# A change to a kernel

A Trainium2 kernel in raw Bass. Each change is traced through the code before it is run; then its result is given, and at the end why.

## The inputs

From the reference program:

~~~python
kernel_name = 'mk_metaformer_d1_conv_nhwc1024_r4_0f139f'
~~~

The reference program's inputs, by name, type and shape:

~~~text
x: float32 [8, 16, 16, 256]
L0_conv_Wq: float32 [256, 256]
L0_conv_bq: float32 [256]
L0_conv_Wk: float32 [256, 256]
L0_conv_bk: float32 [256]
L0_conv_Wv: float32 [256, 256]
L0_conv_bv: float32 [256]
L0_conv_Wo: float32 [256, 256]
L0_conv_bo: float32 [256]
L0_conv_sigma: float32 [1]
L0_ffn_wg: float32 [256, 8]
L0_ffn_w1: float32 [8, 256, 1024]
L0_ffn_w2: float32 [8, 1024, 256]
~~~

## The kernel

This version passes the check below. Parts that the changes do not touch are left out, as marked.

~~~python
import numpy as np
from contextlib import ExitStack
import concourse.bass as bass
from concourse import mybir
B, HH, WW, D = 8, 16, 16, 256
TB = HH * WW
N = B * TB
P = 128
DC = D // P
NT = N // P
E, F = 8, 1024
CAP = N // E
FC = F // P
EPS_C, EPS_T = 1e-6, 1e-5
COL_TOK, COL_GATE, COL_NMR, COL_RSTD = D, D + 1, D + 2, D + 3
RW = D + 4
VW = D + E
# ... lines 18 to 24 stand in the diff
    k = np.arange(P)
    kk = np.arange(TB)
    same_row = (p[:, None] // WW) == (k[None, :] // WW)
    dist_row = np.where(same_row, (p[:, None] % WW - k[None, :] % WW) ** 2, 0)
    same_col = (p[:, None] % WW) == (kk[None, :] % WW)
    dist_col = [np.where(same_col, ((t * P + p[:, None]) // WW - kk[None, :] // WW) ** 2, 0) for t in range(TB // P)]
    upper = k[:, None] <= k[None, :]
# ... lines 32 to 34 left out
    token = (np.arange(NT)[None, :] * P + p[:, None]).astype(np.int32)
    return np.ascontiguousarray(table), ident, np.ascontiguousarray(token)
TABLE_W = 3 * P + 3 * TB + 2 * E
def wait_apart(eng, sem, value, passed):
    wait(eng, sem, value)
    eng.sem_inc(passed, 1)
def wait(eng, sem, value):
    if isinstance(value, int) and value <= 0:
        return
    eng.wait_ge(sem, value)
class Chain:
    def __init__(self, eng, sem, start, steps):
        self.eng, self.sem, self.start, self.steps, self.n = eng, sem, start, steps, 0
# ... lines 48 to 50 left out
    def done(self, instruction=None):
        if instruction is not None:
# ... lines 53 to 56 left out
def build(nc, x, Wq, bq, Wk, bk, Wv, bv, Wo, bo, sigma, wg, w1, w2, tables_in, eye, tokens, slots, out):
    f32, f32r, f16, bf16, i32, u32 = mybir.dt.float32, mybir.dt.float32r, mybir.dt.float16, mybir.dt.bfloat16, mybir.dt.int32, mybir.dt.uint32
    ALU, ACT, AX = mybir.AluOpType, mybir.ActivationFunctionType, mybir.AxisListType
    ctx = ExitStack()
    with ctx:
        def sb(name, shape, dt=f32):
            return ctx.enter_context(nc.sbuf_tensor(name, shape, dt))
        def bank(name):
            return ctx.enter_context(nc.psum_tensor(name, [P, 512], f32))
        def sem(name):
            return ctx.enter_context(nc.semaphore(name))
# ... lines 68 to 73 left out
        token = sb("token", [P, NT], i32)
        upper = sb("upper", [P, P], bf16)
        ones = sb("ones", [P, P], bf16)
        w1_in_sb, w2_in_sb = sb("w1_in_sb", [P, DC, F]), sb("w2_in_sb", [P, FC, D])
        wq_sb, wk_sb, wv_sb, wo_sb = (w2_in_sb[:, DC * n:DC * (n + 1), :] for n in range(4))
# ... lines 79 to 81 left out
        bo_sb = sb("bo_sb", [P, D])
# ... lines 83 to 86 left out
        a_high, a_low = (sb(f"a_{n}", [P, DC, D], f32r) for n in ("high", "low"))
        woT = sb("woT", [P, DC, D])
        m_high, m_low = (sb(f"m_{n}", [P, DC, MW], f32r) for n in ("high", "low"))
# ... lines 90 to 92 left out
        obias = sb("obias", [P, D])
        scrap = sb("scrap", [P, 1])
        minus_half = sb("minus_half", [P, NT])
        sl_sb = sb("sl", [P, NT * RW])
        sl = sl_sb[:, :].rearrange("p (t r) -> p t r", t=NT)
        x_sb = sl_sb[:, 0:NT * D].rearrange("p (t d) -> p t d", t=NT)
# ... lines 99 to 101 left out
        xn = sb("xn", [P, 2, D])
        xb = [sb(f"xb{j}", [P, 2, D]) for j in range(2)]
        xT_high, xT_low = ([sb(f"xT_{n}{j}", [P, DC, TB], f32r) for j in range(2)] for n in ("high", "low"))
        qT_high, qT_low = (sb(f"qT_{n}", [P, DC, TB], f32r) for n in ("high", "low"))
        v_sb = [sb(f"v_sb{j}", [P, 2, VW]) for j in range(2)]
        x_logit = sb("x_logit", [P, 2, E])
        pre_logit = [sb(f"pre_logit{j}", [P, 2, E]) for j in range(2)]
        s_row, s_col = sb("s_row", [P, 2, P]), sb("s_col", [P, 2, TB])
        top, ntop = sb("top", [P, 2, 2]), sb("ntop", [P, 2, 2])
        e_row, e_col = sb("e_row", [P, 2, P]), sb("e_col", [P, 2, TB])
        esum, einv = sb("esum", [P, 4]), sb("einv", [P, 4])
# ... lines 113 to 118 stand in the diff
        ranked, rmax = sb("ranked", [P, 2, E]), sb("rmax", [P, 2])
        chosen = sb("chosen", [P, 2, E], bf16)
        both = sb("both", [P, E], bf16)
        before = [sb(f"before{j}", [P, E], bf16) for j in range(2)]
        gsum = sb("gsum", [P, 2])
        counted, loc, over, place_of = sb("counted", [P, 2, E]), sb("loc", [P, 2]), sb("over", [P, 2]), sb("place_of", [P, 2])
        slot = [sb(f"slot{j}", [P, 2], i32) for j in range(2)]
        empty = sb("empty", [P, RW])
        xs = [sb(f"xs{j}", [P, 2, D]) for j in range(2)]
        xg_high, xg_low = ([sb(f"xg_{n}{j}", [P, DC, CAP], f32r) for j in range(2)] for n in ("high", "low"))
        w1_high, w1_low = ([sb(f"w1_{n}{j}", [P, DC, F], f32r) for j in range(2)] for n in ("high", "low"))
        w2_high, w2_low = ([sb(f"w2_{n}{j}", [P, FC, D], f32r) for j in range(2)] for n in ("high", "low"))
        h_high, h_low = ([sb(f"h_{n}{j}", [P, FC, CAP], f32r) for j in range(2)] for n in ("high", "low"))
        y = [sb(f"y{j}", [P, 2, D]) for j in range(2)]
        goal = [sb(f"goal{j}", [P, 2], i32) for j in range(2)]
# ... lines 134 to 138 left out
        ps_xT, ps_q, ps_s, ps_pT = (halves(b[:, :]) for b in (bank_xT, bank_q, bank_s, bank_pT))
        ps_v, ps_o = two_banks("banks_v"), two_banks("banks_o")
        ps_count = bank_pT[:, 0:2 * E].rearrange("p (a b) -> p a b", a=2)
        ps_wgsum, ps_qbias, ps_obias = bank_pT[:, 0:E], bank_pT[:, E:E + DC], ps_o[:, 1, 0:D]
        ps_ow, ps_wo_wgc = ps_o[:, 0, 0:E], ps_o[:, 0, E:E + DC * E].rearrange("p (a b) -> p a b", a=DC)
        ps_h = [ps_xT, ps_q, ps_s, halves(ps_v[:, 0, :])]
        ps_y = [halves(ps_v[:, 1, :]), ps_pT]
        ps_gT = [halves(ps_o[:, j, :]) for j in range(2)]
        ps_y_last = [ps_gT[0][:, 0, :], ps_y[1][:, 1, :]]
        const_in, eye_in, weights_in, wv_in, small_in, wg_in, token_in = (sem(n) for n in (
            "const_in", "eye_in", "weights_in", "wv_in", "small_in", "wg_in", "token_in"))
        bq_in, rows_in = sem("bq_in"), sem("rows_in")
        x_in = [sem(f"x_in{j}") for j in range(len(X_GROUPS))]
        w1_in, w2_in = sem("w1_in"), sem("w2_in")
        w1_high_ready, w1_split, w2_high_ready, w2_split = (sem(n) for n in ("w1_high_ready", "w1_split", "w2_high_ready", "w2_split"))
        row_free, y_free = sem("row_free"), sem("y_free")
        slots_in = [sem(f"slots_in{j}") for j in range(2)]
        x2_stored = [sem(f"x2_stored{j}") for j in range(2)]
        row_sent = [sem(f"row_sent{j}") for j in range(2)]
        y_sent = [sem(f"y_sent{j}") for j in range(2)]
        slots_empty, empty_ready = sem("slots_empty"), sem("empty_ready")
        tables = sem("tables")
        setup_step = sem("setup_step")
        fold_a, fold_wo, fold_m = sem("fold_a"), sem("fold_wo"), sem("fold_m")
        qbias_made, wgsum_made, wo_wgc_made, obias_made = (sem(n) for n in ("qbias_made", "wgsum_made", "wo_wgc_made", "obias_made"))
        a_high_ready, a_ready, wo_ready, m_high_ready, m_ready, b_ready = (sem(n) for n in (
            "a_high_ready", "a_ready", "wo_ready", "m_high_ready", "m_ready", "b_ready"))
        wgc_ready, wo_wgc_ready, qbias_ready = sem("wgc_ready"), sem("wo_wgc_ready"), sem("qbias_ready")
        var_ready, rstd_ready, nmr_ready, std_ready = (sem(n) for n in ("var_ready", "rstd_ready", "nmr_ready", "std_ready"))
        xn_ready, xb_ready = sem("xn_ready"), sem("xb_ready")
        xT_made, xT_high_ready, xT_ready = sem("xT_made"), sem("xT_high_ready"), sem("xT_ready")
        q_made, q_high_ready, q_ready = sem("q_made"), sem("q_high_ready"), sem("q_ready")
# ... lines 171 to 175 left out
        o_made, x2_ready = sem("o_made"), sem("x2_ready")
        var2_ready, rstd2_ready = sem("var2_ready"), sem("rstd2_ready")
        shifted_ready, lexp_ready = sem("shifted_ready"), sem("lexp_ready")
        chosen_ready, count_made, count_read, slot_ready = (sem(n) for n in ("chosen_ready", "count_made", "count_read", "slot_ready"))
        token_ready = sem("token_ready")
        max_step = sem("max_step")
        attn_step, norm_step, place_step = sem("attn_step"), sem("norm_step"), sem("place_step")
        xs_ready, gT_made, gT_ready = sem("xs_ready"), sem("gT_made"), sem("gT_ready")
        xg_split, h_made, h_high_ready, h_split = sem("xg_split"), sem("h_made"), sem("h_high_ready"), sem("h_split")
# ... lines 185 to 190 left out
        out_view = out_rows.rearrange("(t p) d -> p t d", p=P)
        slots_view = slots.rearrange("(t p) r -> p t r", p=P)
        w1_view = w1.rearrange("e (c p) f -> e p c f", p=P)
        w2_view = w2.rearrange("e (c p) d -> e p c d", p=P)
        def matrix(w):
            return w.rearrange("(c p) d -> p c d", p=P)
        def pairs(eng, first, last, body):
            assert (last - first) % 2 == 1
            with eng.Fori(0, (last - first + 1) // 2) as turn:
                for step in range(2):
                    n = first + step
                    body(turn + n // 2, n % 2)
        def peeled(n, body, **how):
# ... lines 204 to 209 stand in the diff
            pairs(eng, 2, B - 3, body)
            peeled(B - 2, body, last_but_one=True)
            peeled(B - 1, body, last_but_one=True, last=True)
        @block.sync
        def _(sp):
# ... lines 215 to 222 stand in the diff
                sp.dma_start(wg_sb[:, :, :], wg.rearrange("(c p) e -> p c e", p=P)).then_inc(wg_in, 16)
                sp.dma_start(wv_sb, matrix(Wv)).then_inc(wv_in, 16)
                for columns, b in ((bv_sb, bv), (bo_cols, bo)):
                    sp.dma_start(columns[:, :], b.rearrange("(c p) -> p c", p=P)).then_inc(small_in, 16)
            sp.dma_start(table[:, :], tables_in).then_inc(const_in, 16)
            sp.dma_start(w1_in_sb[:, :, :], w1_view[0]).then_inc(w1_in, 16)
            for g in range(2, len(X_GROUPS)):
                load_x(g)
            sp.dma_start(token[:, :], tokens).then_inc(token_in, 16)
            sp.sem_inc(row_free, 4)
            sp.wait_ge(xT_made, 1)
            sp.wait_ge(empty_ready, 1)
            sp.dma_start(slots_view, empty[:, None, :].to_broadcast([P, NT, RW])).then_inc(slots_empty, 16)
            sp.wait_ge(m_ready, 1)
# ... lines 237 to 243 stand in the diff
                sp.sem_inc(row_free, 1)
            peeled(0, store_x2)
            sp.wait_ge(w1_split, 1)
            sp.dma_start(w1_in_sb[:, :, :], w1_view[1]).then_inc(w1_in, 16)
            pairs(sp, 1, B - 2, store_x2)
            peeled(B - 1, store_x2)
            def load_slots(k, j):
                wait(sp, slots_in[j], 16 * k)
                sp.dma_start(sl[:, bass.ds(4 * k + 2 * j, 2), :], slots_view[:, bass.ds(4 * k + 2 * j, 2), :]).then_inc(slots_in[j], 16)
            peeled(0, load_slots)
            peeled(1, load_slots)
# ... lines 255 to 259 left out
            sp.sem_inc(y_free, 2)
            def load_weights(k, j, w1_too=True):
# ... lines 262 to 268 left out
                sp.sem_inc(y_free, 1)
# ... lines 270 to 275 left out
        def _(pool):
            nc.gpsimd.memset(empty[:, :], 0.0).then_inc(token_ready, 1)
            pool.wait_ge(token_ready, 1)
            nc.gpsimd.memset(empty[:, COL_TOK:COL_TOK + 1].bitcast(i32), NOWHERE).then_inc(empty_ready, 1)
            nc.gpsimd.dma_start(sigma_sb[:, :], sigma[None, :].to_broadcast([P, 1])).then_inc(rows_in, 16)
            nc.gpsimd.dma_start(bo_sb[:, :], bo[None, :].to_broadcast([P, D])).then_inc(rows_in, 16)
            def first_rstd(g):
                a, b = X_GROUPS[g]
                pool.wait_ge(var_ready, g + 1)
                nc.gpsimd.tensor_tensor(rstd[:, a:b], var_eps[:, a:b], minus_half[:, a:b], ALU.pow).then_inc(rstd_ready, 1)
                pool.wait_ge(rstd_ready, g + 1)
                nc.gpsimd.tensor_tensor(nmr[:, a:b], minus_mean[:, a:b], rstd[:, a:b], ALU.mult).then_inc(nmr_ready, 1)
                nc.gpsimd.tensor_tensor(std[:, a:b], var_eps[:, a:b], rstd[:, a:b], ALU.mult).then_inc(std_ready, 1)
            for g in range(2):
                first_rstd(g)
            pool.wait_ge(w1_high_ready, DC)
            nc.gpsimd.tensor_tensor(w1_low[0][:, :, :], w1_in_sb[:, :, :], w1_high[0][:, :, :].bitcast(f32), ALU.subtract).then_inc(w1_split, 1)
            for g in range(2, 5):
                first_rstd(g)
# ... lines 295 to 307 stand in the diff
                nc.gpsimd.tensor_tensor(xb[j][:, :, :], x_sb[:, bass.ds(4 * k + 2 * j, 2), :],
                                        obias[:, None, :].to_broadcast([P, 2, D]), ALU.add).then_inc(xb_ready, 1)
                if second and not first:
                    first_rstd(5)
                pool.wait_ge(x_logit_ready, 2 * k + j + 1)
                nc.gpsimd.tensor_tensor(pre_logit[j][:, :, :], x_logit[:, :, :], ow[:, None, :].to_broadcast([P, 2, E]), ALU.add).then_inc(pre_ready, 1)
                if not second:
# ... lines 315 to 317 left out
            def split_w2(n, j):
                for part in range(2):
                    pool.wait_ge(w2_high_ready, 2 * n + part + 1)
                    half = slice(part * FC // 2, (part + 1) * FC // 2)
                    step = nc.gpsimd.tensor_tensor(w2_low[j][:, half, :], w2_in_sb[:, half, :], w2_high[j][:, half, :].bitcast(f32), ALU.subtract)
                step.then_inc(w2_split, 1)
            sweep(pool, batch)
            for n in (B - 2, B - 1):
# ... lines 326 to 328 left out
            for j in range(2):
                pool.wait_ge(x2_stored[j], 16 * (B // 2))
            def scatter_y(k, j, last=False):
                for c in range(2):
                    if last or c == 0:
                        wait_apart(pool, y_ready[j], k + 1 + c, pool_passed)
                    nc.gpsimd.indirect_dma_start(
                        out_rows, bass.IndirectOffsetOnAxis(ap=goal[j][:, c:c + 1].bitcast(u32), axis=0),
                        y[j][:, c, :], None, bounds_check=N - 1, oob_is_err=False).then_inc(y_sent[j], 16)
# ... lines 338 to 340 left out
            pairs(pool, 0, E - 3, expert)
            peeled(E - 2, expert)
            peeled(E - 1, scatter_y, last=True)
        @block.tensor
        def _(pe):
            def product(out_ap, lhs, rhs, columns, rows):
# ... lines 347 to 357 stand in the diff
                i = 2 * k + j
                pe.wait_ge(xn_ready, i + 1)
                wait(pe, xT_ready, i)
                for t in range(2):
                    for c in range(DC):
                        step = nc.tensor.transpose(ps_xT[:, c, t * P:(t + 1) * P], xn[:, t, c * P:(c + 1) * P], ident)
# ... lines 364 to 392 stand in the diff
                pe.wait_ge(prob_ready, i + 1)
                wait(pe, pT_ready, i)
                pe.wait_ge(count_read, i + 1)
                for t in range(2):
                    for c in range(2):
                        step = nc.tensor.transpose(ps_pT[:, c, t * P:(t + 1) * P], prob[:, t, c * P:(c + 1) * P], ident)
                step.then_inc(pT_made, 1)
            def attention_out(k, j, t):
# ... lines 401 to 405 left out
                for c in range(2):
                    step = nc.tensor.matmul(ps_o[:, t, 0:VW], pT[:, c, t * P:(t + 1) * P], v_sb[j][:, c, :], start=c == 0, stop=c == 1)
# ... lines 408 to 416 left out
            def batch(k, j, first=False, second=False, last_but_one=False, last=False):
                if not last:
# ... lines 419 to 430 left out
                if not last and not first:
# ... lines 432 to 434 left out
                if not second:
# ... lines 436 to 438 left out
            def fold_values():
                pe.wait_ge(wo_ready, 1)
                pe.wait_ge(wv_in, 16)
                for d in range(DC):
                    product(ps_v[:, d, 0:D], wv_sb, woT, chunk[d], whole)
                for d in range(DC):
                    step = product(ps_wo_wgc[:, d, :], wo_sb, wgc, chunk[d], whole)
                step.then_inc(wo_wgc_made, 1)
            def fold_value_logits():
                pe.wait_ge(wo_wgc_ready, 1)
                for d in range(DC):
                    step = product(ps_v[:, d, D:VW], wv_sb, wo_wgc, chunk[d], whole)
# ... lines 451 to 458 left out
            def keep_warm(n):
                for _ in range(n):
                    nc.tensor.matmul(ps_xT[:, 0, 0:P], ones_wide[:, :], ones_wide[:, :], start=True, stop=True)
            pe.wait_ge(tables, 1)
            keep_warm(WARM_UP)
            pe.wait_ge(weights_in, 32)
            for d in range(DC):
                step = product(ps_q[:, d, :], wq_sb, wk_sb, chunk[d], whole)
# ... lines 467 to 473 left out
            for c in range(DC):
                for m in range(DC):
                    step = nc.tensor.transpose(ps_s[:, m, c * P:(c + 1) * P], wo_sb[:, c, m * P:(m + 1) * P], ident)
            step.then_inc(fold_wo, 1)
            pe.wait_ge(bq_in, 16)
            pe.wait_ge(wgc_ready, 1)
            for d in range(DC):
                step = product(ps_qbias[:, d:d + 1], wk_sb, bq_sb[:, :].unsqueeze(2), chunk[d], whole)
            step.then_inc(qbias_made, 1)
            pe.wait_ge(a_ready, 1)
            peeled(0, query)
            fold_values()
            sweep(pe, batch)
            keep_warm(WARM_LAST)
            peeled(B - 1, transpose_prob)
            keep_warm(WARM_LAST)
            peeled(B - 1, attention_out, t=0)
            peeled(B - 2, counts)
            peeled(B - 1, attention_out, t=1)
            peeled(B - 1, counts)
            def gather_T(k, j):
                e = 2 * k + j
                pe.wait_ge(xs_ready, e + 1)
                for t in range(2):
                    for c in range(DC):
                        step = nc.tensor.transpose(ps_gT[j][:, c, t * P:(t + 1) * P], xs[j][:, t, c * P:(c + 1) * P], ident)
                step.then_inc(gT_made, 1)
# ... lines 501 to 514 stand in the diff
                pe.wait_ge(w2_split, e + 1)
# ... lines 516 to 524 stand in the diff
                hidden(*((k, 1) if j == 0 else (k + 1, 0)))
                if two_on:
                    gather_T(k + 1, j)
                expert_out(k, j)
            keep_warm(WARM_BETWEEN)
            peeled(0, gather_T)
            peeled(1, gather_T)
# ... lines 532 to 535 left out
            peeled(E - 1, expert_out, last=True)
        @block.scalar
        def _(act):
            act.dma_start(wq_sb, matrix(Wq)).then_inc(weights_in, 16)
            act.dma_start(wo_sb, matrix(Wo)).then_inc(eye_in, 16)
            act.dma_start(ident_sb[:, :], eye).then_inc(eye_in, 16)
            def normalised_x(k, j):
                i = 2 * k + j
                wait(act, xT_made, i)
                for t in range(2):
                    r = 4 * k + 2 * j + t
                    step = nc.scalar.activation(xn[:, t, :], x_sb[:, bass.ds(r, 1), :], ACT.Identity,
                                                scale=rstd[:, bass.ds(r, 1)], bias=nmr[:, bass.ds(r, 1)])
                step.then_inc(xn_ready, 1)
            act.wait_ge(tables, 1)
            nc.scalar.activation(scrap[:, :], ones_wide[:, 0:1], ACT.Exp)
            act.wait_ge(nmr_ready, 1)
            peeled(0, normalised_x)
            def transposed_x(k, j):
                act.wait_ge(xT_made, 2 * k + j + 1)
                nc.scalar.activation(xT_high[j][:, :, :], ps_xT, ACT.Copy).then_inc(xT_high_ready, 1)
            def query(k, j):
                i = 2 * k + j
                act.wait_ge(q_made, i + 1)
                for d in range(DC):
                    step = nc.scalar.activation(qT_high[:, d, :], ps_q[:, d, :], ACT.Identity, bias=qbias[:, d:d + 1])
                step.then_inc(q_high_ready, 1)
# ... lines 563 to 566 left out
            def exponentials(k, j):
                for t in range(2):
                    act.wait_ge(top_ready, 2 * (2 * k + j) + t + 1)
                    nc.scalar.activation(e_col[:, t, :], s_col[:, t, :], ACT.Exp, bias=ntop[:, t, 0:1], accum_out=esum[:, t:t + 1])
                    step = nc.scalar.activation(e_row[:, t, :], s_row[:, t, :], ACT.Exp, bias=ntop[:, t, 1:2], accum_out=esum[:, 2 + t:3 + t])
                step.then_inc(e_ready, 1)
            def values(k, j):
                act.wait_ge(v_made, 2 * k + j + 1)
                wait(act, pre_ready, 2 * k + j)
                nc.scalar.activation(v_sb[j][:, :, :], ps_v[:, :, 0:VW], ACT.Copy).then_inc(v_ready, 1)
                for t in range(2):
                    step = nc.scalar.activation(x_logit[:, t, :], ps_v[:, t, VW:MW], ACT.Copy, scale=std[:, bass.ds(4 * k + 2 * j + t, 1)])
                step.then_inc(x_logit_ready, 1)
            def gate_exp(k, j):
                i = 2 * k + j
# ... lines 582 to 588 stand in the diff
                if not last:
                    transposed_x(*after(k, j))
                if not last_but_one and not first:
                    act.wait_ge(nmr_ready, 4 if second else len(X_GROUPS))
                    normalised_x(k + 1, j)
                if first:
                    values_high()
# ... lines 596 to 601 left out
                if not last:
                    query(*after(k, j))
                if not second:
                    gate_exp(k - 1, j)
                values(k, j)
            def split_w(high, loaded, raw, ready, n, j):
                act.wait_ge(loaded, 16 * (n + 1))
                parts = raw.shape[1] // 2
                for part in range(2):
                    half = slice(part * parts, (part + 1) * parts)
                    nc.scalar.activation(high[j][:, half, :], raw[:, half, :], ACT.Copy).then_inc(ready, 1)
            def split_w1(n, j):
                split_w(w1_high, w1_in, w1_in_sb, w1_high_ready, n, j)
            def split_w2(n, j):
                split_w(w2_high, w2_in, w2_in_sb, w2_high_ready, n, j)
            act.wait_ge(fold_a, 1)
            nc.scalar.activation(a_high[:, :, :], ps_q, ACT.Copy).then_inc(a_high_ready, 1)
            peeled(0, transposed_x)
            act.wait_ge(fold_wo, 1)
            nc.scalar.activation(woT[:, :, :], ps_s, ACT.Copy).then_inc(wo_ready, 1)
# ... lines 622 to 625 left out
            def values_high():
                act.wait_ge(wgc_ready, 1)
                nc.scalar.activation(m_high[:, :, VW:MW], wgc[:, :, :], ACT.Copy)
                act.wait_ge(fold_m, 1)
                nc.scalar.activation(m_high[:, :, 0:VW], ps_v[:, :, 0:VW], ACT.Copy).then_inc(m_high_ready, 1)
            split_w1(0, 0)
            sweep(act, batch)
            peeled(B - 1, transposed_prob)
            peeled(B - 2, gate_exp)
            peeled(B - 1, gate_exp)
            split_w2(0, 0)
            def gathered_T(k, j):
                act.wait_ge(gT_made, 2 * k + j + 1)
                nc.scalar.activation(xg_high[j][:, :, :], ps_gT[j], ACT.Copy).then_inc(gT_ready, 1)
            def hidden(k, j, w2_next=None):
                e = 2 * k + j
                for q in range(FC // 2):
                    act.wait_ge(h_made, (FC // 2) * e + q + 1)
                    nc.scalar.activation(h_high[j][:, 2 * q:2 * q + 2, :], ps_h[q], ACT.Relu).then_inc(h_high_ready, 1)
# ... lines 645 to 659 left out
        def _(dve):
            setup = Chain(dve, setup_step, 0, None)
            nc.vector.memset(ones_wide[:, :], 1.0).then_inc(tables, 1)
            dve.sem_inc(count_read, 2)
            nc.vector.memset(minus_half[:, :], -0.5)
# ... lines 665 to 668 left out
            def first_norm(g):
                a, b = X_GROUPS[g]
                dve.wait_ge(x_in[g], 16)
                for i in range(a, b):
                    setup.mark(nc.vector.bn_stats(stats[:, i, :], x_sb[:, i, :]))
# ... lines 674 to 678 left out
                nc.vector.tensor_scalar(var_eps[:, a:b], mean_var[:, a:b, 1], EPS_C, None, ALU.add).then_inc(var_ready, 1)
            def low_part(low, exact, high):
                return nc.vector.tensor_tensor(low, exact, high.bitcast(f32), ALU.subtract)
            def x_low(k, j):
                dve.wait_ge(xT_high_ready, 2 * k + j + 1)
                low_part(xT_low[j][:, :, :], ps_xT, xT_high[j][:, :, :]).then_inc(xT_ready, 1)
            def query_low(k, j):
                dve.wait_ge(q_high_ready, 2 * k + j + 1)
                for d in range(DC):
                    step = nc.vector.scalar_tensor_tensor(qT_low[:, d, :], ps_q[:, d, :], qbias[:, d:d + 1],
                                                          qT_high[:, d, :].bitcast(f32), ALU.add, ALU.subtract)
                step.then_inc(q_ready, 1)
# ... lines 691 to 696 left out
            def masks():
# ... lines 698 to 705 left out
                setup.done(nc.vector.reciprocal(decay[:, 1:2], decay[:, 0:1]))
                setup.done(nc.vector.tensor_scalar(decay[:, 0:1], decay[:, 1:2], -0.5, None, ALU.mult))
                setup.mark(nc.vector.scalar_tensor_tensor(mask_row[:, :], dist_row, decay[:, 0:1], mask_row[:, :], ALU.mult, ALU.add))
                setup.mark(nc.vector.scalar_tensor_tensor(mask_col[:, :], dist_col, decay[:, 0:1], mask_col[:, :], ALU.mult, ALU.add))
# ... lines 710 to 712 left out
            setup.done(nc.vector.scalar_tensor_tensor(wgc[:, :, :], ps_wgsum.unsqueeze(1).to_broadcast([P, DC, E]), -1.0 / D,
                                                      wg_sb[:, :, :], ALU.mult, ALU.add))
            dve.sem_inc(wgc_ready, 1)
            dve.wait_ge(a_high_ready, 1)
            low_part(a_low[:, :, :], ps_q, a_high[:, :, :]).then_inc(a_ready, 1)
# ... lines 718 to 726 left out
            def values_low():
                dve.wait_ge(m_high_ready, 1)
                low_part(m_low[:, :, VW:MW], wgc[:, :, :], m_high[:, :, VW:MW])
                low_part(m_low[:, :, 0:VW], ps_v[:, :, 0:VW], m_high[:, :, 0:VW]).then_inc(m_ready, 1)
            setup.done()
            def bias_rows():
                dve.wait_ge(obias_made, 1)
                setup.mark(nc.vector.tensor_copy(ow[:, :], ps_ow))
                nc.vector.tensor_tensor(obias[:, :], ps_obias, bo_sb[:, :], ALU.add).then_inc(b_ready, 1)
            def maxima(k, j, between=None):
                start = 4 * (2 * k + j)
                def column(t):
                    nc.vector.tensor_tensor_reduce(
                        out=s_col[:, t, :], in0=ps_s[:, t, :], in1=mask_col[:, t * TB:(t + 1) * TB], scale=1.0,
                        scalar=-3e38, op0=ALU.add, op1=ALU.max, accum_out=top[:, t, 0:1]).then_inc(max_step, 1)
                def own_row(t):
                    nc.vector.tensor_tensor_reduce(
                        out=s_row[:, t, :], in0=ps_s[:, t, t * P:(t + 1) * P], in1=mask_row[:, :], scale=1.0,
                        scalar=-3e38, op0=ALU.add, op1=ALU.max, accum_out=top[:, t, 1:2]).then_inc(max_step, 1)
# ... lines 746 to 757 left out
            def sums(k, j):
                i = 2 * k + j
                dve.wait_ge(e_ready, i + 1)
                nc.vector.reciprocal(einv[:, :], esum[:, :]).then_inc(attn_step, 1)
            def probabilities(k, j):
# ... lines 763 to 767 left out
                for t in range(2):
                    own = prob[:, t, t * P:(t + 1) * P]
                    dve.wait_ge(attn_step, 3 * i + 2 + t)
                    step = nc.vector.scalar_tensor_tensor(own, e_row[:, t, :], einv[:, 2 + t:3 + t], own, ALU.mult, ALU.add)
                step.then_inc(prob_ready, 1)
            def wide(a):
                return a.unsqueeze(2).to_broadcast([P, 2, E])
            def residual(k, j):
# ... lines 776 to 783 stand in the diff
                i = 2 * k + j
                start = 9 * i
# ... lines 786 to 796 stand in the diff
                for t in range(2):
                    nc.vector.bn_aggr(mean_var2[:, t, :], stats2[:, t, :]).then_inc(norm_step, 1)
                dve.wait_ge(norm_step, start + 6)
                nc.vector.tensor_reduce(rmax[:, :], ranked[:, :, :], axis=AX.X, op=ALU.max).then_inc(norm_step, 1)
                dve.wait_ge(norm_step, start + 8)
                nc.vector.tensor_scalar(var_eps2[:, :], mean_var2[:, :, 1], EPS_T, None, ALU.add).then_inc(var2_ready, 1)
                dve.wait_ge(norm_step, start + 9)
                nc.vector.tensor_tensor(chosen[:, :, :], rank, wide(rmax[:, :]), ALU.is_equal).then_inc(chosen_ready, 1)
            def place(k, j):
                i = 2 * k + j
                start = 7 * i
                dve.wait_ge(count_made, i + 1)
                nc.vector.tensor_tensor(counted[:, :, :], ps_count, chosen[:, :, :], ALU.mult).then_inc(count_read, 1)
                nc.vector.tensor_tensor(both[:, :], chosen[:, 0, :], chosen[:, 1, :], ALU.add).then_inc(place_step, 1)
# ... lines 811 to 817 stand in the diff
                nc.vector.scalar_tensor_tensor(place_of[:, :], rmax[:, :], -float(CAP), loc[:, :], ALU.mult, ALU.add).then_inc(place_step, 1)
                nc.vector.tensor_tensor(before[1 - j][:, :], before[j][:, :], both[:, :], ALU.add).then_inc(place_step, 1)
# ... lines 820 to 826 stand in the diff
                if not last:
                    x_low(*after(k, j))
                maxima(k, j, between=None if second else residual)
                if first:
                    values_low()
                if first:
                    first_norm(3)
                    first_norm(4)
                    query_low(*after(k, j))
                elif second:
                    first_norm(5)
                else:
                    choose(k - 1, j)
                sums(k, j)
                if not first and not last:
                    query_low(*after(k, j))
                probabilities(k, j)
                if first:
                    bias_rows()
                if not second:
                    place(k - 1, j)
                    finish_rows(k - 1, j)
                elif not first:
                    dve.wait_ge(token_in, 16)
            def gathered(k, j):
                e = 2 * k + j
                dve.wait_ge(slots_in[j], 16 * (k + 1))
                for t in range(2):
                    r = 4 * k + 2 * j + t
                    step = nc.vector.tensor_scalar(xs[j][:, t, :], sl[:, bass.ds(r, 1), 0:D], sl[:, bass.ds(r, 1), COL_RSTD:COL_RSTD + 1],
                                                   sl[:, bass.ds(r, 1), COL_NMR:COL_NMR + 1], ALU.mult, ALU.add)
                step.then_inc(xs_ready, 1)
            def output_rows(k, j, last=False):
                e = 2 * k + j
                dve.wait_ge(y_free, e + 1)
                nc.vector.tensor_copy(goal[j][:, :], sl[:, bass.ds(4 * k + 2 * j, 2), COL_TOK].bitcast(i32)).then_inc(goal_ready, 1)
                for t in range(2):
                    if last or t == 0:
                        dve.wait_ge(y_made, e + 1 + t)
                    r = 4 * k + 2 * j + t
                    step = nc.vector.scalar_tensor_tensor(y[j][:, t, :], ps_y_last[t] if last else ps_y[j][:, t, :], sl[:, bass.ds(r, 1), COL_GATE:COL_GATE + 1],
                                                          sl[:, bass.ds(r, 1), 0:D], ALU.mult, ALU.add)
                    if last or t == 1:
                        step.then_inc(y_ready[j], 1)
            def split_w1(n, j):
                for c in range(DC):
                    dve.wait_ge(w1_high_ready, DC * n + c + 1)
                    step = nc.vector.tensor_tensor(w1_low[j][:, c, :], w1_in_sb[:, c, :], w1_high[j][:, c, :].bitcast(f32), ALU.subtract)
                step.then_inc(w1_split, 1)
            def gathered_low(k, j):
                dve.wait_ge(gT_ready, 2 * k + j + 1)
                nc.vector.tensor_tensor(xg_low[j][:, :, :], ps_gT[j], xg_high[j][:, :, :].bitcast(f32), ALU.subtract).then_inc(xg_split, 1)
            def hidden_low(k, j):
                e = 2 * k + j
                for q in range(FC // 2):
                    dve.wait_ge(h_high_ready, (FC // 2) * e + q + 1)
                    nc.vector.scalar_tensor_tensor(h_low[j][:, 2 * q:2 * q + 2, :], ps_h[q], 0.0,
                                                   h_high[j][:, 2 * q:2 * q + 2, :].bitcast(f32), ALU.max, ALU.subtract).then_inc(h_split, 1)
            def expert(k, j, two_on=True):
                if two_on:
                    gathered(k + 1, j)
                hidden_low(*((k, 1) if j == 0 else (k + 1, 0)))
                if two_on:
                    gathered_low(k + 1, j)
                    split_w1(2 * k + j + 2, j)
                output_rows(k, j)
            sweep(dve, batch)
            for n in (B - 2, B - 1):
                for part in (residual, choose, place, finish_rows):
                    peeled(n, part)
            split_w1(1, 1)
            for n in range(2):
                peeled(n, gathered)
            for n in range(2):
                peeled(n, gathered_low)
            peeled(0, hidden_low)
            pairs(dve, 0, E - 3, expert)
            peeled(E - 2, expert, two_on=False)
            peeled(E - 1, output_rows, last=True)
_INS = ["x", "L0_conv_Wq", "L0_conv_bq", "L0_conv_Wk", "L0_conv_bk", "L0_conv_Wv", "L0_conv_bv", "L0_conv_Wo",
        "L0_conv_bo", "L0_conv_sigma", "L0_ffn_wg", "L0_ffn_w1", "L0_ffn_w2"]
def kernel(**inputs):
# ... lines 909 to 912 left out
    table, ident, token = shape_constants()
    for name, a in [(n, inputs[n]) for n in _INS] + [("tables", table), ("eye", ident), ("tokens", token)]:
# ... lines 915 to 917 left out
    slots = nc.dram_tensor("slots", [N, RW], mybir.dt.float32, kind="Internal").ap()
    out = nc.dram_tensor("out_0", [B, HH, WW, D], mybir.dt.float32, kind="ExternalOutput").ap()
    build(nc, *args, slots, out)
    r = run_bass_kernel_spmd(nc, [arrays], core_ids=[0])
    return r.results[0]["out_0"]
~~~

## The check

Each version is built for the chip and then run in the instruction-level simulator with its race detector on. The run must end, and the outputs must be finite and agree with the reference within bounds. A version can fail by a data race, a semaphore race, a deadlock, NaN or inf, wrong values, a read of memory that it has not written, or a refusal by the build. The simulator fills memory that was never written with NaN and refuses most reads of bytes that still belong to an earlier tile. The race detector takes semaphore waits and drains, with what follows from them, as order. Queue order serves between TensorE's matmuls and transposes, except in the row-tile case below; on another engine it does not order a compute instruction's write after an earlier compute instruction's read, whatever the distance. It also counts as data races, when nothing orders them, two engines on one PSUM bank and 32-partition quadrant, reads included; two matmuls from different row tiles of one tiling mode into one bank and quadrant; and two Pool instructions in which different Q7 cores both read or both write the same 16 partitions, the cores being counted from each operand's start partition. A wait on an engine's compute instruction covers its earlier compute instructions. Most reads of SBUF or PSUM bytes last written under another tensor's name are refused, padding included.

## Change 1, to the kernel above

~~~diff
--- before.py
+++ after.py
@@ -18,7 +18,7 @@
 MW = D + 2 * E
 NOWHERE = 2 * N
 X_GROUPS = ((0, 2), (2, 4), (4, 6), (6, 8), (8, 12), (12, NT))
-WARM_UP, WARM_LAST, WARM_BETWEEN = 13, 4, 32
+WARM_UP, WARM_LAST, WARM_BETWEEN = 10, 4, 26
 OFF = -1e30
 def shape_constants():
     p = np.arange(P)
@@ -113,6 +113,7 @@
         prob = sb("prob", [P, 2, TB])
         pT = sb("pT", [P, 2, TB])
         row = [sb(f"row{j}", [P, 2, RW]) for j in range(2)]
+        row_last = sb("row_last", [P, 2, RW])
         stats2, mean_var2 = sb("stats2", [P, 2, 6]), sb("mean_var2", [P, 2, 2])
         var_eps2 = sb("var_eps2", [P, 2])
         logit, lmax, shifted, lexp = sb("logit", [P, 2, E]), sb("lmax", [P, 2]), sb("shifted", [P, 2, E]), sb("lexp", [P, 2, E])
@@ -204,6 +205,8 @@
             body(n // 2, n % 2, **how)
         def after(k, j):
             return (k, 1) if j == 0 else (k + 1, 0)
+        def row_of(k, j):
+            return row_last if isinstance(k, int) and 2 * k + j == B - 1 else row[j]
         def sweep(eng, body):
             peeled(0, body, first=True, second=True)
             peeled(1, body, second=True)
@@ -215,8 +218,8 @@
             def load_x(g):
                 a, b = X_GROUPS[g]
                 sp.dma_start(x_sb[:, a:b, :], x_view[:, a:b, :]).then_inc(x_in[g], 16)
+            sp.dma_start(wk_sb, matrix(Wk)).then_inc(weights_in, 16)
             load_x(0)
-            sp.dma_start(wk_sb, matrix(Wk)).then_inc(weights_in, 16)
             load_x(1)
             with nc.allow_non_contiguous_dma(reason="bias columns of 128"):
                 sp.dma_start(bq_sb[:, :], bq.rearrange("(c p) -> p c", p=P)).then_inc(bq_in, 16)
@@ -237,7 +240,7 @@
             sp.dma_start(w2_in_sb[:, :, :], w2_view[0]).then_inc(w2_in, 16)
             def store_x2(k, j):
                 sp.wait_ge(x2_ready, 2 * k + j + 1)
-                sp.dma_start(out_view[:, bass.ds(4 * k + 2 * j, 2), :], row[j][:, :, 0:D]).then_inc(x2_stored[j], 16)
+                sp.dma_start(out_view[:, bass.ds(4 * k + 2 * j, 2), :], row_of(k, j)[:, :, 0:D]).then_inc(x2_stored[j], 16)
                 sp.wait_ge(x2_stored[j], 16 * (k + 1))
                 sp.sem_inc(row_free, 1)
                 sp.wait_ge(row_sent[j], 32 * (k + 1))
@@ -295,13 +298,13 @@
             pool.wait_ge(b_ready, 1)
             def rstd2(k, j):
                 pool.wait_ge(var2_ready, 2 * k + j + 1)
-                nc.gpsimd.tensor_tensor(row[j][:, :, COL_RSTD], var_eps2[:, :], minus_half[:, 0:2], ALU.pow).then_inc(rstd2_ready, 1)
+                nc.gpsimd.tensor_tensor(row_of(k, j)[:, :, COL_RSTD], var_eps2[:, :], minus_half[:, 0:2], ALU.pow).then_inc(rstd2_ready, 1)
             def scatter_rows(k, j):
                 wait_apart(pool, slot_ready, 2 * k + j + 1, pool_passed)
                 for t in range(2):
                     nc.gpsimd.indirect_dma_start(
                         slots, bass.IndirectOffsetOnAxis(ap=slot[j][:, t:t + 1].bitcast(u32), axis=0),
-                        row[j][:, t, :], None, bounds_check=N - 1, oob_is_err=False).then_inc(row_sent[j], 16)
+                        row_of(k, j)[:, t, :], None, bounds_check=N - 1, oob_is_err=False).then_inc(row_sent[j], 16)
             def batch(k, j, first=False, second=False, last_but_one=False, last=False):
                 if not second:
                     rstd2(k - 1, j)
@@ -347,11 +350,20 @@
                 for c in range(DC):
                     step = nc.tensor.matmul(out_ap, lhs[:, c, columns], rhs[:, c, rows], start=c == 0, stop=c == DC - 1)
                 return step
-            def three_passes(out_ap, stationary, moving, start, stop):
-                (a_h, a_l), (b_h, b_l) = stationary, moving
-                nc.tensor.matmul(out_ap, a_h, b_h, start=start, stop=False)
-                nc.tensor.matmul(out_ap, a_h, b_l, start=False, stop=False)
-                return nc.tensor.matmul(out_ap, a_l, b_h, start=False, stop=stop)
+            def three_passes(out_ap, stationary, moving, last="moving", before_last=None):
+                n = len(stationary)
+                for c in range(n):
+                    (a_h, a_l), (b_h, b_l) = stationary[c], moving[c]
+                    second = (a_h, b_l) if last == "stationary" else (a_l, b_h)
+                    nc.tensor.matmul(out_ap, a_h, b_h, start=c == 0, stop=False)
+                    nc.tensor.matmul(out_ap, *second, start=False, stop=False)
+                if before_last:
+                    before_last()
+                for c in range(n):
+                    (a_h, a_l), (b_h, b_l) = stationary[c], moving[c]
+                    third = (a_l, b_h) if last == "stationary" else (a_h, b_l)
+                    step = nc.tensor.matmul(out_ap, *third, start=False, stop=c == n - 1)
+                return step
             chunk = [slice(d * P, (d + 1) * P) for d in range(DC)]
             whole = slice(0, None)
             def transpose_x(k, j):
@@ -364,29 +376,28 @@
                 step.then_inc(xT_made, 1)
             def query(k, j):
                 i = 2 * k + j
-                pe.wait_ge(xT_ready, i + 1)
+                pe.wait_ge(xT_high_ready, i + 1)
                 wait(pe, q_ready, i)
                 for d in range(DC):
-                    for c in range(DC):
-                        step = three_passes(ps_q[:, d, :], (a_high[:, c, chunk[d]], a_low[:, c, chunk[d]]),
-                                            (xT_high[j][:, c, :], xT_low[j][:, c, :]), c == 0, c == DC - 1)
+                    step = three_passes(ps_q[:, d, :], [(a_high[:, c, chunk[d]], a_low[:, c, chunk[d]]) for c in range(DC)],
+                                        [(xT_high[j][:, c, :], xT_low[j][:, c, :]) for c in range(DC)],
+                                        before_last=(lambda: pe.wait_ge(xT_ready, i + 1)) if d == 0 else None)
                 step.then_inc(q_made, 1)
             def scores(k, j):
                 i = 2 * k + j
-                pe.wait_ge(q_ready, i + 1)
+                pe.wait_ge(q_high_ready, i + 1)
                 wait(pe, top_ready, 2 * i)
                 for t in range(2):
-                    for c in range(DC):
-                        step = three_passes(ps_s[:, t, :], (qT_high[:, c, chunk[t]], qT_low[:, c, chunk[t]]),
-                                            (xT_high[j][:, c, :], xT_low[j][:, c, :]), c == 0, c == DC - 1)
+                    step = three_passes(ps_s[:, t, :], [(qT_high[:, c, chunk[t]], qT_low[:, c, chunk[t]]) for c in range(DC)],
+                                        [(xT_high[j][:, c, :], xT_low[j][:, c, :]) for c in range(DC)], last="stationary",
+                                        before_last=(lambda: pe.wait_ge(q_ready, i + 1)) if t == 0 else None)
                 step.then_inc(s_made, 1)
             def values(k, j):
                 i = 2 * k + j
                 wait(pe, x_logit_ready, i)
                 for t in range(2):
-                    for c in range(DC):
-                        step = three_passes(ps_v[:, t, 0:MW], (xT_high[j][:, c, chunk[t]], xT_low[j][:, c, chunk[t]]),
-                                            (m_high[:, c, :], m_low[:, c, :]), c == 0, c == DC - 1)
+                    step = three_passes(ps_v[:, t, 0:MW], [(xT_high[j][:, c, chunk[t]], xT_low[j][:, c, chunk[t]]) for c in range(DC)],
+                                        [(m_high[:, c, :], m_low[:, c, :]) for c in range(DC)])
                 step.then_inc(v_made, 1)
             def transpose_prob(k, j):
                 i = 2 * k + j
@@ -501,14 +512,14 @@
             def hidden(k, j):
                 e = 2 * k + j
                 pe.wait_ge(w1_split, e + 1)
-                pe.wait_ge(xg_split, e + 1)
+                pe.wait_ge(gT_ready, e + 1)
                 for q in range(FC // 2):
                     wait(pe, h_split, (FC // 2) * (e - 1) + q + 1)
                     for u in range(2):
                         f = slice((2 * q + u) * P, (2 * q + u + 1) * P)
-                        for c in range(DC):
-                            step = three_passes(ps_h[q][:, u, :], (w1_high[j][:, c, f], w1_low[j][:, c, f]),
-                                                (xg_high[j][:, c, :], xg_low[j][:, c, :]), c == 0, c == DC - 1)
+                        step = three_passes(ps_h[q][:, u, :], [(w1_high[j][:, c, f], w1_low[j][:, c, f]) for c in range(DC)],
+                                            [(xg_high[j][:, c, :], xg_low[j][:, c, :]) for c in range(DC)],
+                                            before_last=(lambda: pe.wait_ge(xg_split, e + 1)) if q == u == 0 else None)
                     step.then_inc(h_made, 1)
             def expert_out(k, j, last=False):
                 e = 2 * k + j
@@ -516,9 +527,9 @@
                 pe.wait_ge(h_split, (FC // 2) * (e + 1))
                 for t in range(2):
                     own = slice(t * P, (t + 1) * P)
-                    for f in range(FC):
-                        step = three_passes(ps_y_last[t] if last else ps_y[j][:, t, :], (h_high[j][:, f, own], h_low[j][:, f, own]),
-                                            (w2_high[j][:, f, :], w2_low[j][:, f, :]), f == 0, f == FC - 1)
+                    step = three_passes(ps_y_last[t] if last else ps_y[j][:, t, :],
+                                        [(h_high[j][:, f, own], h_low[j][:, f, own]) for f in range(FC)],
+                                        [(w2_high[j][:, f, :], w2_low[j][:, f, :]) for f in range(FC)])
                     if last or t == 1:
                         step.then_inc(y_made, 1)
             def expert(k, j, two_on=True):
@@ -582,7 +593,7 @@
                 act.wait_ge(shifted_ready, i + 1)
                 act.wait_ge(rstd2_ready, i + 1)
                 for t in range(2):
-                    step = nc.scalar.activation(lexp[:, t, :], shifted[:, t, :], ACT.Exp, scale=row[j][:, t, COL_RSTD:COL_RSTD + 1],
+                    step = nc.scalar.activation(lexp[:, t, :], shifted[:, t, :], ACT.Exp, scale=row_of(k, j)[:, t, COL_RSTD:COL_RSTD + 1],
                                                 accum_out=gsum[:, t:t + 1])
                 step.then_inc(lexp_ready, 1)
             def batch(k, j, first=False, second=False, last_but_one=False, last=False):
@@ -776,8 +787,9 @@
                 i = 2 * k + j
                 dve.wait_ge(o_made, i + 1)
                 dve.wait_ge(xb_ready, i + 1)
-                dve.wait_ge(row_free, 2 * i + 2)
-                nc.vector.tensor_tensor(row[j][:, :, 0:D], ps_o[:, :, 0:D], xb[j][:, :, :], ALU.add).then_inc(x2_ready, 1)
+                if row_of(k, j) is not row_last:
+                    dve.wait_ge(row_free, 2 * i + 2)
+                nc.vector.tensor_tensor(row_of(k, j)[:, :, 0:D], ps_o[:, :, 0:D], xb[j][:, :, :], ALU.add).then_inc(x2_ready, 1)
                 dve.wait_ge(pre_ready, i + 1)
                 nc.vector.tensor_tensor(logit[:, :, :], ps_o[:, :, D:VW], pre_logit[j][:, :, :], ALU.add).then_inc(norm_step, 1)
             def choose(k, j):
@@ -786,11 +798,11 @@
                 dve.wait_ge(norm_step, start + 1)
                 nc.vector.tensor_reduce(lmax[:, :], logit[:, :, :], axis=AX.X, op=ALU.max).then_inc(norm_step, 1)
                 dve.wait_ge(x2_ready, i + 1)
-                nc.vector.bn_stats(stats2[:, 0, :], row[j][:, 0, 0:D]).then_inc(norm_step, 1)
+                nc.vector.bn_stats(stats2[:, 0, :], row_of(k, j)[:, 0, 0:D]).then_inc(norm_step, 1)
                 dve.wait_ge(norm_step, start + 2)
                 nc.vector.tensor_tensor(shifted[:, :, :], logit[:, :, :], wide(lmax[:, :]), ALU.subtract).then_inc(shifted_ready, 1)
-                nc.vector.bn_stats(stats2[:, 1, :], row[j][:, 1, 0:D]).then_inc(norm_step, 1)
-                nc.vector.tensor_copy(row[j][:, :, COL_TOK].bitcast(i32), token[:, bass.ds(4 * k + 2 * j, 2)]).then_inc(norm_step, 1)
+                nc.vector.bn_stats(stats2[:, 1, :], row_of(k, j)[:, 1, 0:D]).then_inc(norm_step, 1)
+                nc.vector.tensor_copy(row_of(k, j)[:, :, COL_TOK].bitcast(i32), token[:, bass.ds(4 * k + 2 * j, 2)]).then_inc(norm_step, 1)
                 dve.wait_ge(norm_step, start + 4)
                 dve.wait_ge(shifted_ready, i + 1)
                 nc.vector.scalar_tensor_tensor(ranked[:, :, :], shifted[:, :, :], 0.0, rank, ALU.is_equal, ALU.mult).then_inc(norm_step, 1)
@@ -811,7 +823,7 @@
                 dve.wait_ge(count_read, i + 3)
                 nc.vector.tensor_reduce(loc[:, :], counted[:, :, :], axis=AX.X, op=ALU.add).then_inc(place_step, 1)
                 dve.wait_ge(rstd2_ready, i + 1)
-                nc.vector.scalar_tensor_tensor(row[j][:, :, COL_NMR], mean_var2[:, :, 0], -1.0, row[j][:, :, COL_RSTD],
+                nc.vector.scalar_tensor_tensor(row_of(k, j)[:, :, COL_NMR], mean_var2[:, :, 0], -1.0, row_of(k, j)[:, :, COL_RSTD],
                                                ALU.mult, ALU.mult).then_inc(place_step, 1)
                 dve.wait_ge(place_step, start + 2)
                 nc.vector.tensor_scalar(over[:, :], loc[:, :], float(CAP), float(NOWHERE), ALU.is_gt, ALU.mult).then_inc(place_step, 1)
@@ -820,7 +832,7 @@
             def finish_rows(k, j):
                 i = 2 * k + j
                 dve.wait_ge(lexp_ready, i + 1)
-                nc.vector.reciprocal(row[j][:, :, COL_GATE], gsum[:, :]).then_inc(place_step, 1)
+                nc.vector.reciprocal(row_of(k, j)[:, :, COL_GATE], gsum[:, :]).then_inc(place_step, 1)
                 dve.wait_ge(place_step, 7 * i + 6)
                 nc.vector.scalar_tensor_tensor(slot[j][:, :], place_of[:, :], float(CAP * E - 1), over[:, :], ALU.add, ALU.add).then_inc(slot_ready, 1)
             def batch(k, j, first=False, second=False, last_but_one=False, last=False):
~~~

### Trace

1. The hunks, in order:
   - WARM_UP goes 13 to 10 and WARM_BETWEEN 32 to 26.
   - New SBUF buffer `row_last` [P, 2, 260] fp32.
   - New helper `row_of`, which returns `row_last` when k is a Python int and 2k+j is 7.
   - The Wk load moves ahead of `load_x(0)` (semaphores weights_in, x_in[0]).
   - `store_x2`, `rstd2`, `scatter_rows`, `gate_exp`, `residual`, `choose`, `place` and `finish_rows` use `row_of`.
   - `three_passes` takes lists, reorders the products and can wait before its third pass.
   - `query`, `scores`, `values`, `hidden` and `expert_out` call it. `query` waits xT_high_ready then xT_ready, `scores` q_high_ready then q_ready, `hidden` gT_ready then xg_split.
   - `residual` skips the row_free wait for batch 7.

2. Constants and the load. `keep_warm` writes only ps_xT with fewer repeats. The Wk DMA writes slices of w2_in_sb and the x load writes x_sb, so the swap moves neither onto shared bytes. `pe.wait_ge(weights_in, 32)` still counts two DMAs, one from each issuing queue.

3. Space. `row_last` adds 2*260*4 = 2080 bytes per partition. Some allocations are left out, so no total can be formed, and the growth is small.

4. Are all batch 7 uses peeled, with an int k? `pairs(eng, 2, B - 3, body)` covers 2..5, and the sweep bodies work on k-1. `pairs(sp, 1, B - 2, store_x2)` covers 1..6, then `peeled(B - 1, store_x2)` gives (3, 1). DVE peels 6 and 7, and ACT has `peeled(B - 1, gate_exp)`. The Pool tail is left out, but its loop is `for n in (B - 2, B - 1)`, with Python ints. All uses agree.

5. Is every column of `row_last` written before the scatter reads 260 columns? `residual` writes 0:256, `choose` COL_TOK, Pool `rstd2` COL_RSTD, `place` COL_NMR and `finish_rows` COL_GATE. `slot_ready` follows on DVE. Nothing stays NaN.

6. Query, i=0. PE has waited `a_ready` 1, so a_low exists, and xT_high_ready 1 gives xT_high. With last="moving" the first passes are a_h·x_h and a_l·x_h; a_h·x_l comes after `pe.wait_ge(xT_ready, i + 1)` at d=0. d=1 is later on PE. Bank ps_q: from i=1 on `wait(pe, q_ready, i)` covers DVE's earlier read, at i=0 the `a_ready` wait does, and DVE's x_low reads ps_xT, another bank. For i=3 the values are 4, 3, 4; for i=7 they are 8, 7, 8. Closed.

7. Scores. last="stationary" makes the second product qT_high·xT_low. xT_low was awaited in the same batch's query, and qT_low is first used after the q_ready wait at t=0. PE writes ps_s while DVE reads ps_q: different banks. `wait(pe, top_ready, 2 * i)` guards ps_s; at i=0 the fold's ACT read is covered by `pe.wait_ge(wo_ready, 1)` in `fold_values`, before the sweep.

8. Hidden, e=0. The h_split values are 4*(-1)+q+1, that is -3 to 0, so there is no wait. Could DVE still be reading ps_xT, ps_q or ps_s? `gather_T` waited xs_ready 1, a DVE increment after all of the sweep's reads. gT_ready 1 covers ACT's reads of ps_v. At e=1 the waits are 1 to 4, and at e=7 25 to 28. xg_low is first used after xg_split e+1 at q=u=0. gather_T(e+2) rewrites ps_gT[j] after hidden(e) waited xg_split e+1. DVE's read of ps_gT and PE's writes of ps_h lie in different banks.

9. Accumulation. Each group starts at c=0 and finishes before the next group in its bank starts, so a bit clear over the bank meets only finished groups, whose data it does not change. The Trainium skill's PSUM page warns about two groups open at once in one bank and quadrant; none are. `expert_out` keeps its full waits, and its 24 products are only reordered.

10. Deadlock. Each new early wait is for a signal that the old later one already implied (xT_high_ready before xT_ready, and so on). No cycle is added, and the skipped row_free wait only removes an edge.

11. What else did the removed wait protect? SP starts row_free at 4. Per batch it adds 1 after x2_stored and, after `sp.wait_ge(row_sent[j], 32 * (k + 1))`, `sp.sem_inc(row_free, 1)`. The old wait for i=7 was 16 = 4 + 12, i.e. batches 0..5 fully done, including row_sent[1] at 96: both scatters of batch 5 landed. The wait at i=6 is 14, batches 0..4 only.

12. Which bytes do batch 5's scatters read? row[1], which batch 7 no longer writes, and `ap=slot[j][:, t:t + 1]`, i.e. slot[1]. Batch 7's `finish_rows` still writes `slot[j][:, :]` with j=1: slot was not given a last copy. Is that write ordered after batch 5's DMA?

13. DVE's waits for batch 7 in `residual`, `choose`, `place` and `finish_rows` are: o_made 8, xb_ready 8, pre_ready 8, norm_step, x2_ready, shifted_ready, count_made, count_read, rstd2_ready 8, lexp_ready 8 and place_step. All are incremented by compute engines. None is row_sent, and none comes from SP after a row_sent wait.

14. Does rstd2_ready 8 help? Pool increments it after issuing batch 5's scatters. That shows issue, not the DMA's completion. The Trainium skill's DMA page gives the completion semaphore as the ordering a kernel author has. Against this, SWDGE descriptors are built on the Q7 cores, so the offsets may be consumed by Pool at issue. Then rstd2_ready, a later Pool instruction, would cover the read. The Trainium skill does not say when the offset column is read. Lines 326-328 of the Pool tail are left out; no printed line there waits on row_sent.

15. Other users of the skipped wait: xb[1] is written by Pool under its own semaphores, and `place_of`, `over` and `before` have no DMA reader. slot[1] is the only exposed buffer.

16. Weighing. The matrix passes, banks and `row_last` columns all close. The open point is slot[1]: batch 5's scatter DMA reads it and batch 7's `finish_rows` writes it, with the row_free edge that covered this pair gone. The forecast is a data race there, moderated by the possibility that the offsets count as read by Pool at issue.

Verdict before the run: it fails with a data race (chance of passing: 42 in 100).

### Result

The version failed with a data race.

~~~text
RaceCondition: Single-core race (core 0)
WRITE(slot1) without proper synchronization with prior op READ(slot1) that updates row_sent1 to 80, but this WRITE only waited on row_sent1 >= 64.
Prior Instruction I-371 :  PL DMACopy out=[dt.float32@slots_set:[[260, 2048], [1, 260]]] in=[dt.float32@row1_set:[[520, 128], [1, 260]], dt.uint32@slot1_set:[[2, 128], [1, 1]], R[Pool_val_2047_369]] queue=qPoolDynamic mode=Copy oob_is_err=False cce_op=AluOpType.bypass single_packet=False ant_dge_precooked=False  update:S[row_sent1]+=16
Current Instruction I-2510 : DVE TensorScalarPtr wait:S[place_step]>=55 out=[dt.int32@slot1_set:[[2, 128], [1, 2]]] in=[dt.float32@place_of_set:[[2, 128], [1, 2]], 2047, dt.float32@over_set:[[2, 128], [1, 2]]] op0=AluOpType.add reverse0=False op1=AluOpType.add reverse1=False apply_transpose=False is_tensor_scalar_addr=False is_scalar_tensor_tensor=True is_tensor_tensor_scan=False negate_second_output=False  update:S[slot_ready]++1
~~~

## Trying a fix

Step 12 found this fault. I-2510 is batch 7's `slot[j]` write, place_step 55 = 7*7+6; I-371 is batch 5's first scatter, raising row_sent1 from 64 to 80. `finish_rows` must wait for row_free 16; a separate slot buffer would leave row_sent1 racing.

~~~diff
--- before.py
+++ after.py
@@ -835,4 +835,6 @@
                 nc.vector.reciprocal(row_of(k, j)[:, :, COL_GATE], gsum[:, :]).then_inc(place_step, 1)
                 dve.wait_ge(place_step, 7 * i + 6)
+                if row_of(k, j) is row_last:
+                    dve.wait_ge(row_free, 2 * i + 2)
                 nc.vector.scalar_tensor_tensor(slot[j][:, :], place_of[:, :], float(CAP * E - 1), over[:, :], ALU.add, ALU.add).then_inc(slot_ready, 1)
             def batch(k, j, first=False, second=False, last_but_one=False, last=False):
~~~

row_free 16 = 4 + 12 follows SP's wait for row_sent1 at 96, so both batch 5 scatters finish before the slot write. Batch 7's scatters follow through slot_ready, so their increments also come after that wait. `residual` still starts without row_free. No cycle appears: batch 5 needs nothing from batch 7's slot write. No space is added. What remains is a fault in the reordered products that the first message hid, which the printed waits make unlikely. Chance of passing: 88 in 100.

The patched version passed the check.

The run confirms that waiting in `finish_rows` for row_free 16 closes the fault; it was not run on a chip. Batch 7's slot write again comes after batch 5's scatters, as it did before change 1; the missing order between the two was the fault. "must wait" is too strong: by the printed lines a separate slot buffer plus its own completion semaphore, with SP's wait for batch 7's scatters moved to it, would also serve. No run tested a slot buffer alone; its race on `row_sent[1]` rests on the printed waits.

## Why change 1 failed

The deciding rule is the one that the message applies and step 14 names: a compute write to bytes that a DMA reads must be ordered after the DMA's completion, here known through `row_sent1`; its issue is not enough. Before the change, `residual` waited on `row_free` for `row[j]`, and as DVE's `finish_rows` comes later, that wait protected `slot[j]` as well. Whether a chip would be harmed is open: it depends on when the offset column is read after issue.

The trace in hindsight. The forecast was right, and steps 11 to 13 decided it; their counts hold on recounting. The result settles step 14's doubt for the check: it holds the offset read to the DMA's completion, so `rstd2_ready` does not cover it. Steps 4 and 14 partly rested on the left-out Pool tail. Step 15 looked only at buffers and did not reach the shared semaphore `row_sent[1]`: without the old wait, batch 7's increments are ordered neither after SP's wait for 96 nor after batch 5's increments that it counts. The patched version orders them after that wait, through `row_free` and `slot_ready`.

To carry over. When a wait is dropped because one buffer gets its own copy, list every other buffer and semaphore that the wait kept apart, including the offset operand of an indirect DMA.
